# A change to a kernel

A Trainium2 kernel in Tile. Each change is traced through the code before it is run; then its result is given, and at the end why.

## The reference

~~~python
import numpy as np
import jax
import jax.numpy as jnp
def _softmax(x, axis=-1):
    return jax.nn.softmax(x, axis=axis)
def _gelu(x):
    return jax.nn.gelu(x, approximate=True)
def _silu(x):
    return jax.nn.silu(x)
def _sigmoid(x):
    return jax.nn.sigmoid(x)
def _layernorm(x, axis=-1, eps=1e-05):
    m = jnp.mean(x, axis=axis, keepdims=True)
    v = jnp.var(x, axis=axis, keepdims=True)
    return (x - m) / jnp.sqrt(v + eps)
def _scatter_add(tgt, idx, src, axis=0):
    return tgt.at[idx].add(src)
def _segment_sum(src, seg, n):
    return jax.ops.segment_sum(src, seg, n)
kernel_name = 'mk_gnn_resnorm_d1_gnn_r8_658456'
def setup_inputs(seed: int=0):
    np.random.seed(seed)
    _w = jnp.asarray
    def _rec_inputs():
        import jax
        import jax.numpy as jnp
        _gk = jax.random.key(seed)
        x = -0.0005121 + 1.001 * jax.random.normal(jax.random.fold_in(_gk, 1), (12500, 64), jnp.float32)
        src = jax.random.randint(jax.random.fold_in(_gk, 2), (400000,), 0, 12500, jnp.int32)
        dst = jnp.minimum((12500 * jax.random.uniform(jax.random.fold_in(_gk, 3), (400000,)) ** 2.0).astype(jnp.int32), 99999)
        _o = jnp.argsort(dst, stable=True)
        src = src[_o]
        dst = dst[_o]
        edge_attr_64 = -9.77346e-05 + 0.999888 * jax.random.normal(jax.random.fold_in(_gk, 12), (400000, 64), jnp.float32)
        return (x, src, dst, edge_attr_64)
    x, src, dst, edge_attr_64 = _rec_inputs()
    def _L0_gnn_setup():
        import jax, jax.numpy as jnp
        import numpy as np
        N_NODES = 6250
        N_EDGES = 100000
        NDIM_IN = 64
        EDIM = 64
        NDIM_OUT = 64
        key = jax.random.key(seed)
        ks = jax.random.split(key, 8)
        def xav(k, shape):
            fan_in, fan_out = (shape[0], shape[-1])
            std = np.sqrt(2.0) * np.sqrt(2.0 / (fan_in + fan_out))
            return jax.random.normal(k, shape, dtype=jnp.float32) * std
        return {'nfeats': jax.random.normal(ks[0], (N_NODES, NDIM_IN), dtype=jnp.float32), 'efeats': jax.random.normal(ks[1], (N_EDGES, EDIM), dtype=jnp.float32), 'W_ne': xav(ks[2], (NDIM_IN + EDIM, NDIM_OUT)), 'W_attn': xav(ks[3], (2 * NDIM_IN + EDIM, 1)), 'b_attn': jnp.zeros((1,), dtype=jnp.float32), 'W_out': xav(ks[4], (NDIM_IN + NDIM_OUT, NDIM_OUT)), 'src': jax.random.randint(ks[5], (N_EDGES,), 0, N_NODES, dtype=jnp.int64 if jax.config.jax_enable_x64 else jnp.int32), 'dst': jax.random.randint(ks[6], (N_EDGES,), 0, N_NODES, dtype=jnp.int64 if jax.config.jax_enable_x64 else jnp.int32)}
    _L0_gnn_all = _L0_gnn_setup()
    _L0_gnn_in = {k: v for k, v in _L0_gnn_all.items() if k in ('W_ne', 'W_attn', 'b_attn', 'W_out')}
    del _L0_gnn_all
    return {'x': x, 'src': src, 'dst': dst, 'edge_attr_64': edge_attr_64, 'L0_gnn_W_ne': _L0_gnn_in['W_ne'], 'L0_gnn_W_attn': _L0_gnn_in['W_attn'], 'L0_gnn_b_attn': _L0_gnn_in['b_attn'], 'L0_gnn_W_out': _L0_gnn_in['W_out']}
def reference(x, src, dst, edge_attr_64, L0_gnn_W_ne, L0_gnn_W_attn, L0_gnn_b_attn, L0_gnn_W_out):
    import jax
    import jax.numpy as jnp
    def _L0_gnn_ref(nfeats, efeats, W_ne, W_attn, b_attn, W_out, src, dst):
        import jax, jax.numpy as jnp
        import numpy as np
        N_NODES = 6250
        N_EDGES = 100000
        NDIM_IN = 64
        EDIM = 64
        NDIM_OUT = 64
        N = nfeats.shape[0]
        h_src = nfeats[src]
        h_dst = nfeats[dst]
        z_att = jnp.concatenate([h_src, h_dst, efeats], axis=-1)
        e = jax.nn.leaky_relu(z_att @ W_attn + b_attn, negative_slope=0.01)[:, 0]
        m = jnp.concatenate([h_src, efeats], axis=-1) @ W_ne
        emax = jax.ops.segment_max(e, dst, num_segments=N)
        ex = jnp.exp(e - emax[dst])
        denom = jax.ops.segment_sum(ex, dst, num_segments=N)
        alpha = ex / denom[dst]
        z = jax.ops.segment_sum(alpha[:, None] * m, dst, num_segments=N)
        out = jax.nn.relu(jnp.concatenate([nfeats, z], axis=-1) @ W_out)
        return out
    x = _layernorm(x + _L0_gnn_ref(x, edge_attr_64, L0_gnn_W_ne, L0_gnn_W_attn, L0_gnn_b_attn, L0_gnn_W_out, src, dst), axis=-1)
    return x
_drawn_inputs = setup_inputs
def setup_inputs(seed=0):
    import zlib
    import numpy as np
    out = dict(_drawn_inputs(seed))
    spreads = {}
    factors = {}
    for name, (base, spread) in spreads.items():
        noise = np.random.default_rng([zlib.crc32(name.encode()), seed]).standard_normal(out[name].shape)
        drawn = base * np.exp(spread * noise) if base else spread * noise
        out[name] = jnp.asarray(drawn.astype(out[name].dtype))
    for name, factor in factors.items():
        out[name] = (out[name] * factor).astype(out[name].dtype)
    return out
~~~

## The kernel

This version passes the check below. Parts that the changes do not touch are left out, as marked.

~~~python
from contextlib import ExitStack, nullcontext
import concourse.bass as bass
import concourse.tile as tile
from concourse import mybir
from concourse.bass import ds
from concourse.masks import make_identity
from concourse._compat import with_exitstack
F32 = mybir.dt.float32
I32 = mybir.dt.int32
AF = mybir.ActivationFunctionType
OP = mybir.AluOpType
AX = mybir.AxisListType
P = 128
T = 4
GE = P * T
# ... lines 16 to 21 left out
S = 48
BG = 32
BIG = 6
LOWS = 6
SG = 4
BS = 16
DO = BS + 1
# ... lines 29 to 40 stand in the diff
NOD = NODS[-1][1]
DBL = 2
HB = 4
RING = 2048
# ... lines 45 to 52 left out
def sorted_path(ctx, tc, x, dst, idx, edge, w_ne, w_attn, b_attn, w_out, out, flag):
    nc = tc.nc
    N, D = x.shape
    E = edge.shape[0]
    NB = (N + P - 1) // P
    NFULL = N // P
    TAIL = N - NFULL * P
    NG = idx.shape[0]
    REST = E - (NG - 1) * GE
    RP = REST // T
    assert REST == P and NG % BG
    within = "a destination is a node"
    const = ctx.enter_context(tc.tile_pool(name="const", bufs=1))
    dram = ctx.enter_context(tc.tile_pool(name="dram", bufs=1, space=bass.MemoryType.DRAM))
# ... lines 67 to 74 left out
    DG = sum(ROUNDS)
    BD = max(ROUNDS)
    assert DO + BD <= BG
    begins = [sum(ROUNDS[:d]) for d in range(DB + 1)]
    left = NG - DG - sum(sizes)
    while left > 0:
        sizes.insert(0, min(left, BS))
        left -= sizes[0]
    starts = [DG + sum(sizes[:k]) for k in range(len(sizes))]
    def width(g):
        q = min(1.0, (g + 1) / NG)
        return min(S, int(42 * q + 7) // 4 * 4)
    widths = [width(b0 + G) for b0, G in zip(starts, sizes)]
    NK = len(sizes)
    chunk_sizes = [n for n, many in CHUNKS for _ in range(many)]
    chunk_ends = {sum(chunk_sizes[:c + 1]): n for c, n in enumerate(chunk_sizes)}
    assert HC * ND == P and HC * D <= 512 and sum(chunk_sizes) == DG == NODS[-1][0]
    def nodes_of(g):
        return next(n for upto, n in NODS if g < upto)
    def each_of(g):
        return next(n for upto, n in EACHS if g < upto)
# ... lines 96 to 100 left out
    edges_ = sorted({*begins, *(upto for upto, _ in NODS), *(upto for upto, _ in EACHS)})
    spans = list(zip(edges_, edges_[1:]))
# ... lines 103 to 117 left out
    wins = [dram.tile([P, S], F32, name=f"wins{k}") for k in range((NG + P - 1) // P)]
# ... lines 119 to 133 left out
    places = const.tile([P, NB * NOD], I16, name="places")
    nc.gpsimd.iota(places, pattern=[[1, NB * NOD]], base=0, channel_multiplier=0,
                   allow_small_or_imprecise_dtypes=True)
    s_src = const.tile([P, NB], F32, name="s_src")
    low, place = (const.tile([P, T, DG], F32, name=n) for n in ("low", "place"))
    high, slot_ = (const.tile([P, T, DG], BF16, name=n) for n in ("high", "slot_"))
# ... lines 140 to 150 left out
    counts = const.tile([P, NB, ND], F32, name="counts")
# ... lines 152 to 159 left out
    feats = loop.enter_context(tc.tile_pool(name="feats", bufs=ZB))
    tiny = loop.enter_context(tc.tile_pool(name="tiny", bufs=2))
    psum = loop.enter_context(tc.tile_pool(name="psum", bufs=2, space=bass.MemoryType.PSUM))
    def cut(bank, *widths):
        at, out_ = 0, []
        for w in widths:
            out_.append(bank[:, at:at + w])
            at += w
        assert at <= 512
        return out_
    fixed = psum.tile([P, 512], F32, name="fixed", bufs=1)
    slots, w_edge, alpha, win, ysum, scrap = cut(fixed, S, D, T * BG, SG * S, SG * T, 8)
    w_edge = w_edge.unsqueeze(1)
    alpha0 = alpha
    alpha = alpha.rearrange("p (t g) -> p t g", t=T)
    win = win.rearrange("p (g s) -> p g s", g=SG)
    ysum = ysum.rearrange("p (g t) -> p g t", g=SG)
    soft = psum.tile([P, 512], F32, name="soft", bufs=1)
# ... lines 178 to 189 stand in the diff
        for a, b in zip(begins, begins[1:]):
            nc.sync.dma_start(out=srcs[:, a:b], in_=idx[a:b].rearrange("g p c -> p g c"))
        return srcs
    def dense_limits():
        fit = pre.tile([P, 2, DG], F32, name="fit", bufs=1)
        at = 0
        for upto, n in NODS:
            nc.gpsimd.memset(fit[:, 0, at:upto], 1.0 - n)
            nc.gpsimd.memset(fit[:, 1, at:upto], -float(min(FIT, n)))
# ... lines 199 to 205 stand in the diff
        nc.scalar.activation(ends_, srcs[:, :, T:2 * T].rearrange("p g t -> p t g"), AF.Copy)
        nc.vector.tensor_scalar(parted[0], ids_, 7, None, op0=OP.logical_shift_right)
        nc.scalar.activation(high, parted[0], AF.Copy)
        nc.vector.tensor_scalar(parted[1], ids_, P - 1, None, op0=OP.bitwise_and)
        nc.scalar.activation(low, parted[1], AF.Copy)
        def wide(a):
            return a.unsqueeze(1).to_broadcast([P, T, DG])
        nc.vector.tensor_tensor(slot_, ends_, wide(d0b[:, 0:DG]), op=OP.subtract)
        nc.vector.tensor_tensor(ends_, slot_, wide(fit[:, 0]), op=OP.add)
        nc.vector.tensor_reduce(fars[:, NK:NK + 1], ends_, axis=AX.XY, op=OP.max)
        nc.vector.tensor_tensor(place, high, wide(fit[:, 1]), op=OP.mult)
        nc.vector.tensor_tensor(place, place, slot_, op=OP.subtract)
# ... lines 218 to 225 stand in the diff
        srcs = chunks.tile([P, BS, 2 * T], I32, name="srcs", bufs=3)
        last = g0 + G == NG
        if last:
            nc.vector.memset(srcs, 0)
            nc.sync.dma_start(out=srcs[0:RP, G - 1], in_=idx[NG - 1, P - RP:P])
        for a in range(0, G - last, SG if k == 0 else G):
            b = min(a + (SG if k == 0 else G), G - last)
            nc.sync.dma_start(out=srcs[:, a:b], in_=idx[g0 + a:g0 + b].rearrange("g p c -> p g c"))
        return srcs
    def as_floats(k, srcs):
        G = sizes[k]
        nc.scalar.activation(pp[:, :, 0:G], srcs[:, 0:G, T:2 * T].rearrange("p g t -> p t g"), AF.Copy)
    def slots_of(k):
        g0, G = starts[k], sizes[k]
        drel = chunks.tile([P, T, BG], F32, name="drel", bufs=3)
        nc.vector.tensor_tensor(drel[:, :, 0:G], pp[:, :, 0:G],
                                d0b[:, g0:g0 + G].unsqueeze(1).to_broadcast([P, T, G]), op=OP.subtract)
# ... lines 243 to 248 left out
    def in_turn(loads):
        ahead_ = None
        for load in loads:
            if ahead_ is not None:
                tc.add_manual_dep(load.ins, ahead_.name,
                                  mybir.DependencyInfo(mybir.DependencyClass.Sync, mybir.DependencyReason.DATA),
# ... lines 255 to 261 stand in the diff
                                      "(g p t) f -> p g (t f)", p=P, t=T))
                for a in range(0, whole, HALF))
        if whole < n:
            nc.sync.dma_start(out=ze[0:RP, n - 1],
                              in_=edge[E - REST:E, :].rearrange("(p t) f -> p t f", t=T))
        return ze
    issued = []
    def gather(g0, n, srcs, b0, plain):
        zx = feats.tile([P, SG, T, EW + D], F32, name="zx")
        for g in range(n):
            for t in range(T):
                r = RP if g0 + g == NG - 1 else P
                at = srcs[0:r, g0 + g - b0, t:t + 1]
                issued.append(nc.gpsimd.indirect_dma_start(
                    out=zx[0:r, g, t, 1:EW] if plain else zx[0:r, g, t, 0:EW], out_offset=None,
                    in_=x[:, :] if plain else table[:, :],
                    in_offset=bass.IndirectOffsetOnAxis(ap=at, axis=0)).ins)
# ... lines 279 to 284 left out
    def ahead_of(g0, n, b0):
        Sk = widths[starts.index(b0)]
        ze = early.pop(g0) if g0 in early else edges(g0, n)
        wrow = tiny.tile([P, SG, S], F32, name="wrow")[:, :, 0:Sk]
        for k in range(g0 // P, (g0 + n - 1) // P + 1):
            a, b1 = max(g0, k * P), min(g0 + n, (k + 1) * P)
            by = nc.sync if b0 > DG else nc.scalar
            by.dma_start(out=wrow[:, a - g0:b1 - g0, :],
                              in_=wins[k][a - k * P:b1 - k * P, 0:Sk].unsqueeze(0).to_broadcast([P, b1 - a, Sk]))
        fetched[g0] = ze, wrow
    def rows_of(g0, n):
        assert g0 + n < NG or n == 1
        return RP if g0 + n == NG else P
    def scores(g0, n, zx, drel, b0, plain):
# ... lines 299 to 301 left out
        ze, wrow = fetched.pop(g0)
        nc.scalar.activation(win[0:r, 0:n, 0:Sk], wrow[0:r, 0:n, :], AF.Copy)
        nc.scalar.activation(zx[0:r, 0:n, :, EW:EW + D], ze[0:r, 0:n], AF.Copy)
# ... lines 305 to 318 left out
        at = pr[:, :, :, 0:Sk]
# ... lines 320 to 325 left out
    def dense_edges(g0, n, name, by_group):
# ... lines 327 to 334 left out
        else:
            def one(g):
                at = (to[:, g // 2 * 2 * T:(g // 2 * 2 + 2) * T].rearrange("p (t g) f -> p t g f", g=2)[:, :, g % 2, :]
# ... lines 338 to 355 left out
        nc.scalar.activation(flat_, row, AF.Square, bias=p_col)
        nc.scalar.activation(flat_, flat_, AF.Relu, scale=-1.0, bias=1.0)
        return hot
    def spare():
        return psum.tile([P, SG, P], F32, name="pg", bufs=4).rearrange("p a b -> p (a b)")
# ... lines 361 to 365 left out
    def look_rows(g0, n, loads):
        ed, wrow = loads
        many = nodes_of(g0)
        assert many == nodes_of(g0 + n - 1)
        pr = feats.tile([P, SG, T, D], F32, name="pr", bufs=1)
        total = tiny.tile([P, 2, EACH, T], F32, name="total")[:, :, 0:n]
        nc.vector.tensor_tensor(pr[:, 0:n], ed[:, 0:n], w_edge.unsqueeze(1).to_broadcast([P, n, T, D]), op=OP.mult)
        nc.vector.tensor_reduce(total[:, 0], pr[:, 0:n], axis=AX.X, op=OP.add)
        at = pr[:, 0].rearrange("p t f -> p (t f)")[:, 0:n * T * many].rearrange("p (g t n) -> p g t n", g=n, n=many)
        nc.vector.tensor_tensor(at, slots[:, 0:many].unsqueeze(1).unsqueeze(1).to_broadcast([P, n, T, many]),
                                slot_[:, :, g0:g0 + n].rearrange("p t g -> p g t").unsqueeze(3).to_broadcast([P, n, T, many]),
                                op=OP.is_equal)
        nc.vector.tensor_tensor(at, at, wrow[:, 0:n].unsqueeze(2).to_broadcast([P, n, T, many]), op=OP.mult)
        nc.vector.tensor_reduce(total[:, 1], at, axis=AX.X, op=OP.add)
        y0 = kept_at(g0)
        nc.vector.tensor_tensor(y_dense[:, :, y0:y0 + n].rearrange("p t g -> p g t"), total[:, 0], total[:, 1], op=OP.add)
    def look_scores(g, found):
        pr = feats.tile([P, SG, T, D], F32, name="pr", bufs=1)
        hits = pr.rearrange("p g t f -> p (g t f)")[:, 0:T * NB].rearrange("p (t h) -> p t h", t=T)
        nc.vector.tensor_tensor(hits, count_[:, 0:NB].unsqueeze(1).to_broadcast([P, T, NB]),
                                high[:, :, g:g + 1].to_broadcast([P, T, NB]), op=OP.is_equal)
# ... lines 387 to 391 left out
    def dense_counts(g):
        highs, lows = [], []
        wide = NB * min(FIT, nodes_of(g))
        for t in range(T):
            hi = big().rearrange("l p t -> l (p t)")[:, 0:wide]
            nc.scalar.activation(hi, places[:, 0:wide], AF.Square, bias=place[:, t, g:g + 1])
            nc.scalar.activation(hi, hi, AF.Relu, scale=-1.0, bias=1.0)
            lows.append(work.tile([P, P], F32, name="lows", bufs=LOWS))
            nc.vector.tensor_scalar(lows[t], count_, low[:, t, g:g + 1], kept[:, t, kept_at(g):kept_at(g) + 1],
                                    op0=OP.is_equal, op1=OP.mult)
            highs.append(hi)
# ... lines 403 to 415 stand in the diff
            rel[0:1, g:g + 1], engines=(EngineType.DVE,), min_val=0, max_val=ND - nodes_of(g),
            skip_runtime_bounds_check_because=within)
# ... lines 418 to 426 stand in the diff
            skip_runtime_bounds_check_because=within)
        at = counts[:, :, ds(vs[0], 1)]
        nc.vector.tensor_scalar(at, at, fac, None, op0=OP.mult)
    def dense_weights(g0, n):
        many = nodes_of(g0)
        w = tiny.tile([P, T * EACH * NOD], F32, name="wd", bufs=1)[:, 0:T * EACH * many]
        w = w.rearrange("p (t g n) -> p t g n", t=T, n=many)
        for j in range(n):
            nc.vector.tensor_tensor(w[:, :, j], slots[:, 0:many].unsqueeze(1).to_broadcast([P, T, many]),
                                    slot_[:, :, g0 + j:g0 + j + 1].to_broadcast([P, T, many]), op=OP.is_equal)
# ... lines 437 to 439 left out
    def node_of(g):
        _, vs = nc.values_load_multi_w_load_instructions(
            dn[0:1, g:g + 1], engines=(EngineType.DVE,), min_val=0, max_val=DN - 1,
            skip_runtime_bounds_check_because=within)
        return vs[0]
    def edge_products(g0, n, ep, w, bank_):
        many = nodes_of(g0)
        z = bank_[:, T * NB:T * NB + (n + n % 2) * many].rearrange("p (g n) -> p g n", n=many)
        flat_ = ep.rearrange("p a f -> p (a f)")
        for h in range(0, n, 2):
            of = flat_[:, h * T * D:min(h + 2, EACH) * T * D]
# ... lines 451 to 454 left out
            for i, (rows_, cols) in enumerate(steps):
                nc.tensor.matmul(z[:, h:h + 2], rows_, cols, start=(i == 0), stop=(i + 1 == len(steps)), skip_group_check=True)
        return g0, n, z
    def edge_sum(g0, n, z):
        for c in range(n + n % 2):
            of = slice(c % 2 * D, (c % 2 + 1) * D)
            at = acce[of, ds(node_of(g0 + min(c, n - 1)), nodes_of(g0))]
            nc.vector.tensor_tensor(at, at, z[of, c, :], op=OP.add)
    def node_products(g0):
        pairs = psum.tile([P, SG, P], F32, name="pg", bufs=4).rearrange("p a b -> p (a b)")
        for h0 in range(0, NB, HC):
            m = min(HC, NB - h0)
            nc.tensor.matmul(pairs[0:m * ND, 0:m * D], counts[:, h0:h0 + m, :].rearrange("l h n -> l (h n)"),
                             xall[:, h0:h0 + m, 1:EW], start=(h0 == 0), stop=(h0 + m == NB), skip_group_check=True)
# ... lines 469 to 483 left out
    def node_sum(g0, z):
        at = accd[0:D, ds(node_of(g0), ND)]
        nc.vector.tensor_tensor(at, at, z, op=OP.add)
# ... lines 487 to 498 left out
    def neighbours(k, d=None):
        g0, G = starts[k], sizes[k]
# ... lines 501 to 506 left out
        for to, g0, n in rows_:
            for h in range(HQ):
# ... lines 509 to 513 left out
                if n > r0:
                    at = dst[(g0 + r0) * GE + h * P - 1:(g0 + r0) * GE + h * P]
# ... lines 516 to 528 left out
        nc.scalar.activation(same, step, AF.Relu, bias=1.0)
# ... lines 530 to 533 left out
        nc.scalar.activation(mask, pen, AF.Relu, bias=1.0)
# ... lines 535 to 687 left out
    def add_in(g0, n, pg, b0, fac):
        Sk = widths[starts.index(b0)]
        _, vs = nc.values_load_multi_w_load_instructions(
# ... lines 691 to 699 left out
    before = ExitStack()
# ... lines 701 to 717 left out
    for c0 in range(0, NB, CB):
# ... lines 719 to 728 left out
        xts.append(xt)
# ... lines 730 to 733 left out
    nc.sync.dma_start(out=meet, in_=dst[DG * GE - 1:DG * GE + 1].unsqueeze(0))
    sd = pre.tile([P, NB], F32, name="sd", bufs=1)
    NW = len(wins)
    d0p = pre.tile([P, NW], I32, name="d0p", bufs=1)
    wks = [counts.rearrange("p h n -> p (h n)")[:, k * S:(k + 1) * S] for k in range(NW)]
    nc.scalar.activation(w_dst, attn[:, D:2 * D], AF.Copy)
    nc.scalar.activation(w_src, attn[:, 0:D], AF.Copy)
# ... lines 741 to 743 left out
    with before:
        def window(k):
            nc.gpsimd.indirect_dma_start(
                out=wks[k], out_offset=None, in_=sdflat.rearrange("(r s) -> r s", s=S),
                in_offset=bass.IndirectOffsetOnAxis(ap=d0p[:, k:k + 1], axis=1))
        def dots(c0, c1, by, to):
            prod = pre.tile([P, 2 * CB, D], F32, name="prod")
            n = c1 - c0
            nc.vector.tensor_tensor(prod[:, :n, :], xall[:, c0:c1, 1:EW],
                                    by.unsqueeze(1).to_broadcast([P, n, D]), op=OP.mult)
# ... lines 754 to 758 left out
        nc.scalar.dma_start(out=sdflat[NB * P:SD].unsqueeze(0), in_=zero)
        nc.sync.dma_start(out=d0p[:, 0:NW - 1], in_=dst[0:(NW - 1) * P * GE].rearrange("(k p e) -> p k e", p=P, e=GE)[:, :, 0])
        nc.sync.dma_start(out=d0p[0:NG - (NW - 1) * P, NW - 1:NW],
                          in_=dst[(NW - 1) * P * GE:E].rearrange("(e o) -> e o", o=1)[0:E - (NW - 1) * P * GE:GE, :])
        with tc.manual_schedule(engines={EngineType.DVE, EngineType.Pool, EngineType.Activation, EngineType.PE, EngineType.SP}):
            lots0 = [(g0, SG) for g0 in range(DG, DG + sizes[0], SG)]
            ahead = [gather(g0, n, lists[0], DG, True) for g0, n in lots0[:2]]
            for c0 in range(0, NB, CB):
                dots(c0, min(c0 + CB, NB), w_dst, sd[:, c0:min(c0 + CB, NB)])
            nc.vector.tensor_scalar(sd, sd, b_col, None, op0=OP.add)
            psd = psum.tile([P, SG, P], F32, name="pg", bufs=4)[0:NB, 0, :]
            nc.tensor.transpose(psd, sd, ident)
            sdt = pre.tile([NB, P], F32, name="sdt", bufs=1)
# ... lines 772 to 778 stand in the diff
                dots(c0, c1, w_src, xall[:, c0:c1, 0])
                nc.sync.dma_start(
                    out=table[c0 * P:c1 * P, :].rearrange("(b p) f -> p b f", p=P),
                    in_=xall[:, c0:c1, :])
            pwt = psum.tile([P, SG, P], F32, name="pg", bufs=4)
# ... lines 784 to 793 left out
            for g0 in range(0, NG, 3 * P):
                n = min(3 * P, NG - g0)
                pb = psum.tile([P, SG, P], F32, name="pg", bufs=4).rearrange("p k n -> p (k n)")
                nc.tensor.matmul(pb[:, :n], ones_row, d0f[:, g0:g0 + n], start=True, stop=True)
                nc.scalar.activation(d0b[:, g0:g0 + n], pb[:, :n], AF.Copy)
            nc.vector.tensor_scalar(dn, d0f[:, 0:DG + 1], float(DN - 1), None, op0=OP.min)
            relf = pre.tile([1, DG], F32, name="relf", bufs=1)
            at = 0
            for n, many in CHUNKS:
                chunked = [a.rearrange("o (c g) -> o c g", g=n) for a in (relf[:, at:at + n * many], d0f[:, at:at + n * many])]
                nc.vector.tensor_tensor(chunked[0], chunked[1], chunked[1][:, :, 0:1].to_broadcast([1, many, n]), op=OP.subtract)
                at += n * many
            room = pre.tile([1, DG], F32, name="room", bufs=1)
            for a, b in spans:
                nc.vector.memset(room[:, a:b], float(ND - nodes_of(a)))
            over_ = pre.tile([1, DG], F32, name="over_", bufs=1)
            nc.vector.tensor_tensor(over_, relf, room, op=OP.subtract)
            nc.vector.tensor_reduce(fars[0:1, NK + len(spans):NK + len(spans) + 1], over_, axis=AX.X, op=OP.max)
            nc.vector.tensor_tensor(relf, relf, room, op=OP.min)
            nc.vector.tensor_scalar(rel, relf, 0.0, None, op0=OP.max)
            nc.vector.tensor_scalar(d0i, d0i, RING - 1, None, op0=OP.bitwise_and)
            window(0)
            ahead += [gather(g0, n, lists[0], DG, True) for g0, n in lots0[2:]]
            for k in range(1, NW):
                window(k)
            nc.scalar.activation(s_src, xall[:, :, 0], AF.Copy)
            nc.scalar.activation(count_, places[:, 0:P], AF.Copy)
            parted_row = pre.tile([DG, P, T], I32, name="parted_row", bufs=1)
            nc.vector.tensor_scalar(parted_row, ids[:, :, 0:T], P - 1, None, op0=OP.bitwise_and)
            low_row = pre.tile([DG, P, T], BF16, name="low_row", bufs=1)
            nc.scalar.activation(low_row, parted_row, AF.Copy)
# ... lines 825 to 828 left out
            nc.vector.tensor_tensor(of_next[:, 2:3], of_next[:, 2:3], of_next[:, 3:4], op=OP.is_equal)
# ... lines 830 to 832 left out
            nc.vector.tensor_scalar(earlies[:, NK + 2:NK + 3], d0b[:, DG:DG + 1], -1.0, float(DN - 1), op0=OP.mult, op1=OP.add)
        last_of_front = nc.vector.memset(scrap_row, 0.0).ins
    work = loop.enter_context(tc.tile_pool(name="work", bufs=2))
# ... lines 836 to 838 left out
    def late_of(k):
        nc.vector.tensor_scalar(lates[:, k:k + 1], d0b[:, starts[k] + sizes[k] - 1:starts[k] + sizes[k]],
                                float(S - RING - zeroed[-1] * P), None, op0=OP.add)
    def raised():
# ... lines 843 to 848 left out
        pbad = psum.tile([P, SG, P], F32, name="pg", bufs=4)[0:1, 0, 0:4]
# ... lines 850 to 872 left out
    def x_part(c0, xtt, po, opens):
        for j in range(0, size_of(c0), 2):
            nc.tensor.matmul(po[:, j:j + 2, :], xtt[:, j // 2, :], twice, start=opens and j == 0, stop=False,
                             skip_group_check=True)
# ... lines 877 to 884 left out
    def behind_front(c0, po):
        unwrap(c0)
        for j in range(size_of(c0)):
            nc.tensor.matmul(po[:, j, :], sums_of(c0, j), both, start=False, stop=True,
                             skip_group_check=True)
        return c0, po
    def finish2(c0, xtt):
# ... lines 892 to 895 left out
        for j in range(n):
            nc.tensor.matmul(po[:, j, :], sums_of(c0, j), both, start=False, stop=bool(c0), skip_group_check=True)
            if not c0:
                nc.tensor.matmul(po[:, j, :], acce[:, j * P:(j + 1) * P], edge_both, start=False, stop=True,
                                 skip_group_check=True)
# ... lines 901 to 934 left out
    due = [[] for _ in sizes]
    k = 0
    for c0 in (DBL, *range(NBC, NB, NBC)):
        share = min(1.0, (c0 + size_of(c0)) * P / N) ** 0.5
        need = E * share + LATE * (E * share * (1.0 - share)) ** 0.5 + GE / 4
        while k + 1 < len(sizes) and starts[k + 1] * GE < need:
            k += 1
        due[k].append(c0)
    with loop:
        carry = None
        done = []
        lots = [[(g0, min(SG, b0 + G - g0)) for g0 in range(b0, b0 + G, SG)] for b0, G in zip(starts, sizes)]
# ... lines 947 to 951 left out
        def add_up(most=SG * BG):
            while sums and most:
# ... lines 954 to 960 left out
        def some_products():
            if later:
                k, g0, n, zx, w, b0, fac, g, pg = later[0]
                pg = bank(k) if pg is None else pg
                upto = min(n, g + SG // 2)
                products(k, pg, zx, w, range(g, upto), n=n if g == 0 else None)
                later[0][7:] = [upto, pg]
                if upto == n:
                    later.pop(0)
                    behind.append((g0, n, pg, b0, fac))
        looks, counting, open_counts = list(range(DG)), [], []
# ... lines 972 to 980 stand in the diff
            for n in range(4):
                next(steps)
                between_(n)
            try:
                next(steps)
                assert False
            except StopIteration as end:
                return end.value
        with tc.manual_schedule(engines={EngineType.PE, EngineType.DVE, EngineType.Activation, EngineType.SP, EngineType.Pool}):
            ready, turns = {}, []
            resting, batch_looks, batch_counts = None, [], []
            for k in range(2):
                as_floats(k, lists[k])
                ready[k] = slots_of(k)
            about = between(0)
            at_ends(*about)
            nc.scalar.dma_start(out=wins[0], in_=wks[0])
            ahead_of(*flat[0])
            turned_x, ready_x, open_ = finish0(DBL), None, None
            block0 = edges_of = chunk_of = opened = fac_d = summed = shared = None
            for k, G in enumerate(sizes):
                b0 = starts[k]
                final = k + 1 == len(sizes)
                srcs, drel = lists.pop(k), ready.pop(k)
                more = k + 2 < len(sizes)
                if more:
# ... lines 1007 to 1013 stand in the diff
                    resting = at_rest.pop(0) if at_rest and joined is None and len(alike(list(counting))) == len(counting) else None
                    assert resting is None or resting + 1 < DB or cleaned[-1] >= 2 * NBC
                if k + 1 < len(sizes):
# ... lines 1017 to 1020 left out
                for i, (g0, n) in enumerate(lots[k]):
                    if g0 in follows:
                        ahead_of(*follows[g0])
                    if k and i == 0 and batch_looks:
                        loads = look_loads(batch_looks[0], len(batch_looks))
                        rows_ahead = [look_row(batch_looks[0])]
                    if joined is not None and i == 0:
                        nc.scalar.activation(yraw[:, :, DO:DO + ROUNDS[joined]], y_dense[:, :, kept_at(begins[joined]):kept_at(begins[joined]) + ROUNDS[joined]], AF.Copy)
                    if k == 0 and i == len(lots[k]) - 1:
                        for j in range(1, NW):
                            m = min(P, NG - j * P)
                            nc.sync.dma_start(out=wins[j][0:m, :], in_=wks[j][0:m])
                    hot = scores(g0, n, tiles[i], drel, b0, k == 0)
                    if i == 0:
                        if chunk_of is not None:
                            opened = node_products(chunk_of)
                        if edges_of or batch_looks or chunk_of is not None:
# ... lines 1038 to 1040 left out
                    parts.append((g0, n, tiles[i], hot))
                    if k and i == 1 and (batch_looks or batch_counts or joined is not None):
                        add_up()
                    if k and i < min(2, len(batch_looks)):
                        turns.append(look_turn(rows_ahead.pop(0)))
                        if i + 1 < len(batch_looks):
                            rows_ahead.append(look_row(batch_looks[i + 1]))
                    if k and i == 1 and batch_looks:
                        seen.append((batch_looks[0], look_products(turns.pop(0), shared)))
                    if k == 1 and i == 1:
# ... lines 1051 to 1058 stand in the diff
                        finish3(*open_)
                        open_ = None
                    if i == 0:
                        about = lines_of(*about)
                        if turned_x:
                            ready_x, turned_x = finish1(*turned_x), None
                        if due[k] and not final:
                            nc.vector.tensor_scalar(earlies[:, k:k + 1], d0b[:, starts[k + 1]:starts[k + 1] + 1],
                                                    -float((due[k][-1] + size_of(due[k][-1])) * P), None, op0=OP.add)
# ... lines 1068 to 1072 left out
                    if resolved_at is not None and not looks and not counting and not batch_counts and k >= resolved_at + 1:
# ... lines 1074 to 1080 left out
                    if final and i == 1:
                        assert block0 == ()
# ... lines 1083 to 1086 left out
                        assert NB - NBC // 2 <= c0 < NB
                        x1 = finish1(*finish0(c0))
                        fronts.append(front(*x1, pps[:, 3 * P:512].rearrange("p (j d) -> p j d", d=D), False))
                node_z = None
                def dense_step(n):
# ... lines 1092 to 1099 left out
                    if n in (0, 3):
                        while open_counts:
                            dense_sum(*open_counts.pop(0))
                    if n > 1 and behind:
                        sums.append(behind.pop(0))
                    add_up(1)
                    for _ in range(2 if n == 0 else 1):
# ... lines 1107 to 1114 left out
                    if n + 1 < len(batch_looks):
                        if n:
                            turns.append(look_turn(rows_ahead.pop(0)))
                            if n + 2 < len(batch_looks):
# ... lines 1119 to 1125 stand in the diff
                    at = node_of(fac_at[0])
                    for a1 in (accd[:, ds(at, 1)], acce[:, ds(at, 1)]):
                        nc.vector.tensor_scalar(a1, a1, fac_d, None, op0=OP.mult)
                    fac_d = None
                if joined is not None:
                    d, dense_carry = joined, carry_d
                    nc.scalar.activation(kept[:, :, kept_at(begins[d]):kept_at(begins[d]) + ROUNDS[d]], alpha[:, :, DO:DO + ROUNDS[d]], AF.Copy)
                    if joint is not None:
                        assert fac_d is None
# ... lines 1135 to 1138 left out
                while later:
# ... lines 1140 to 1143 left out
                assert not seen and (not final or not open_counts)
                sums.extend(behind)
                behind.clear()
                if final:
                    for i, (g0, n, zx, w) in enumerate(lasts):
                        pg = bank(k)
                        products(k, pg, zx, w, range(n), rows_of(g0, n), n)
                        sums.append((g0, n, pg, b0, fac if i == 0 else None))
# ... lines 1152 to 1154 left out
                if batch_counts:
                    edges_of = (batch_counts[0], len(batch_counts), rows_again,
                                dense_weights(batch_counts[0], len(batch_counts)))
                    if batch_counts[-1] + 1 in chunk_ends:
                        chunk_of = batch_counts[-1] + 1 - chunk_ends[batch_counts[-1] + 1]
# ... lines 1160 to 1162 left out
                if done and ready_x:
                    assert done.pop(0) == ready_x[0]
# ... lines 1165 to 1189 left out
def general_path(ctx, tc, x, dst, idx, edge, w_ne, w_attn, b_attn, w_out, out):
    nc = tc.nc
    N, D = x.shape
    E = edge.shape[0]
    NB = (N + P - 1) // P
    NFULL = N // P
    TAIL = N - NFULL * P
    NG = idx.shape[0]
# ... lines 1198 to 1200 left out
    const = ctx.enter_context(tc.tile_pool(name="const", bufs=1))
    dram = ctx.enter_context(tc.tile_pool(name="dram", bufs=1, space=bass.MemoryType.DRAM))
# ... lines 1203 to 1234 left out
    with tc.tile_pool(name="pre", bufs=2) as pre:
# ... lines 1236 to 1262 left out
    with tc.tile_pool(name="rng", bufs=1) as rng, \
            tc.tile_pool(name="rngp", bufs=1, space=bass.MemoryType.PSUM) as rngp:
# ... lines 1265 to 1288 left out
        hi = rng.tile([P, 1], F32, name="hi")
        nc.vector.tensor_scalar(lo, part, float(P), None, op0=OP.mult)
# ... lines 1291 to 1296 left out
        nc.vector.tensor_scalar(met, pmin, hi, None, op0=OP.is_le)
# ... lines 1298 to 1331 left out
    work = ctx.enter_context(tc.tile_pool(name="work", bufs=2))
    tiny = ctx.enter_context(tc.tile_pool(name="tiny", bufs=4))
# ... lines 1334 to 1369 left out
        nc.scalar.activation(pen, pd, AF.Abs, bias=negslot, scale=FAR)
# ... lines 1371 to 1379 left out
    def maxima(b, pd, pen, psc):
# ... lines 1381 to 1391 left out
        bias = tiny.tile([P, 3], F32, name="bias")
        nc.vector.tensor_scalar(bias, sb, top, None, op0=OP.subtract)
        nc.vector.tensor_copy(sb[:, 2:3], top)
        nc.scalar.activation(pd, m, AF.Exp, bias=bias[:, 0:1])
        low = work.tile([P, T, P], F32, name="low")
        nc.scalar.activation(low, m, AF.Exp, bias=bias[:, 1:2], scale=SLOPE)
# ... lines 1398 to 1417 left out
    with tc.tile_pool(name="psum", bufs=2, space=bass.MemoryType.PSUM) as psum:
# ... lines 1419 to 1446 left out
    with tc.tile_pool(name="fin", bufs=2) as fin, \
            tc.tile_pool(name="finp", bufs=2, space=bass.MemoryType.PSUM) as finp:
# ... lines 1449 to 1537 left out
def kernel(x, src, dst, edge_attr_64, L0_gnn_W_ne, L0_gnn_W_attn, L0_gnn_b_attn, L0_gnn_W_out):
# ... lines 1539 to 1554 left out
    for name, a in arrays.items():
        a = np.ascontiguousarray(a)
        maps[f"in_{name}_dram"] = a
        args.append(nc.dram_tensor(f"in_{name}_dram", a.shape, mybir.dt.from_np(a.dtype),
                                   kind="ExternalInput").ap())
    args.append(nc.dram_tensor("out_0_dram", arrays["x"].shape, F32, kind="ExternalOutput").ap())
# ... lines 1561 to 1564 left out
~~~

## The check

Each version is built for the chip and then run in the instruction-level simulator with its race detector on. The run must end, and the outputs must be finite and agree with the reference within bounds. A version can fail by a data race, a semaphore race, a deadlock, NaN or inf, wrong values, a read of memory that it has not written, or a refusal by the build. The simulator fills memory that was never written with NaN and refuses most reads of bytes that still belong to an earlier tile. Tile gives a tile its slot at its first write; tiles of one tag take their slots in the order in which the code first writes them, while other ready work may be reordered; a deadlock over slots is found when the kernel is built.

## Change 1, to the kernel above

~~~diff
--- before.py
+++ after.py
@@ -29,12 +29,12 @@
 HQ = 4
 EW = 65
 ZB = 8
-ROUNDS = (12, 12, 12, 12, 12, 12, 12, 12, 8)
+ROUNDS = (12, 12, 12, 12, 12, 12, 12, 12, 12, 12)
 DB = len(ROUNDS)
-EACHS = ((104, 3),)
-EACH = EACHS[0][1]
-CHUNKS = ((36, 1), (12, 2), (6, 1), (9, 1), (6, 4), (5, 1))
-NODS = ((18, 2), (36, 3), (60, 4), (87, 5), (104, 6))
+EACHS = ((84, 4), (120, 3))
+EACH = max(n for _, n in EACHS)
+CHUNKS = ((36, 1), (12, 2), (8, 3), (6, 6))
+NODS = ((16, 2), (36, 3), (60, 4), (87, 5), (108, 6), (120, 7))
 FIT = 5
 ND = 32
 HC = 4
@@ -178,12 +178,12 @@
     yraw, ev, scan1, scan2 = cut(soft, T * BG, P, P, P)
     yraw = yraw.rearrange("p (t g) -> p t g", t=T)
     lines = psum.tile([P, 512], F32, name="lines", bufs=1)
-    ends, ini, pp, w_src = cut(lines, 2 * P, 8, T * BS, D)
+    ends, ini, pp, w_src, seventh = cut(lines, 2 * P, 8, T * BS, D, NB)
     pp = pp.rearrange("p (t g) -> p t g", t=T)
     ends = ends[0:1].rearrange("o (k i) -> o k i", k=2)
     pps = psum.tile([P, 512], F32, name="pps", bufs=1)
     pens, sixth, count_ = cut(pps, 2 * P, P, P)
-    sixth, w_dst = sixth[:, 0:NB], sixth[:, 0:D]
+    more_nodes, w_dst = (sixth[:, 0:NB], seventh), sixth[:, 0:D]
     pens = pens[0:1].rearrange("o (k i) -> o k i", k=2)
     def dense_list():
         srcs = pre.tile([P, DG, 2 * T], I32, name="dense_srcs", bufs=1)
@@ -199,7 +199,7 @@
             at = upto
         return fit
     def dense_places(srcs, fit):
-        assert max(n for _, n in NODS) <= FIT + 1
+        assert max(n for _, n in NODS) <= FIT + len(more_nodes)
         ids_ = srcs[:, :, 0:T].rearrange("p g t -> p t g")
         parted = [pre.tile([P, T, DG], I32, name="parted") for _ in range(2)]
         ends_ = pre.tile([P, T, DG], F32, name="ends_", bufs=1)
@@ -218,8 +218,9 @@
         for a, b in spans:
             if nodes_of(a) > FIT:
                 moved = pre.tile([P, T, b - a], F32, name="moved", bufs=1)
-                nc.vector.tensor_scalar(moved, high[:, :, a:b], FIT - 1.0, -float(FIT * (NB - 1)), op0=OP.mult, op1=OP.add)
-                nc.vector.scalar_tensor_tensor(moved, slot_[:, :, a:b], float(FIT), moved, op0=OP.is_equal, op1=OP.mult)
+                nc.vector.tensor_scalar(moved, slot_[:, :, a:b], 1.0 - NB, None, op0=OP.mult)
+                nc.vector.scalar_tensor_tensor(moved, high[:, :, a:b], FIT - 1.0, moved, op0=OP.mult, op1=OP.add)
+                nc.vector.scalar_tensor_tensor(moved, slot_[:, :, a:b], FIT - 0.5, moved, op0=OP.is_ge, op1=OP.mult)
                 nc.vector.tensor_tensor(place[:, :, a:b], place[:, :, a:b], moved, op=OP.add)
     def listed(k):
         g0, G = starts[k], sizes[k]
@@ -255,7 +256,7 @@
                                   reason="one large load in flight")
             ahead_ = load.ins
     def edges(g0, n):
-        ze = feats.tile([P, SG, T, D], F32, name="ze", bufs=3)
+        ze = feats.tile([P, SG, T, D], F32, name="ze", bufs=2)
         whole = min(n, NG - 1 - g0)
         in_turn(nc.sync.dma_start(out=ze[:, a:min(a + HALF, whole)].rearrange("p g t f -> p g (t f)"),
                                   in_=edge[(g0 + a) * GE:(g0 + min(a + HALF, whole)) * GE, :].rearrange(
@@ -403,13 +404,14 @@
         to = psum.tile([P, SG, P], F32, name="pg", bufs=4).rearrange("p a b -> p (a b)")[:, 0:wide]
         for t in range(T):
             nc.tensor.matmul(to, lows[t], highs[t], start=(t == 0), stop=(t == T - 1))
-        if nodes_of(g) > FIT:
+        for j in range(nodes_of(g) - FIT):
+            at = wide + j * NB
             hi = big().rearrange("l p t -> l (p t)")[:, 0:T * NB].rearrange("l (t h) -> l t h", t=T)
             for t in range(T):
-                nc.scalar.activation(hi[:, t], places[:, wide:wide + NB], AF.Square, bias=place[:, t, g:g + 1])
+                nc.scalar.activation(hi[:, t], places[:, at:at + NB], AF.Square, bias=place[:, t, g:g + 1])
             nc.scalar.activation(hi, hi, AF.Relu, scale=-1.0, bias=1.0)
             for t in range(T):
-                nc.tensor.matmul(sixth, lows[t], hi[:, t], start=(t == 0), stop=(t == T - 1), skip_group_check=True)
+                nc.tensor.matmul(more_nodes[j], lows[t], hi[:, t], start=(t == 0), stop=(t == T - 1), skip_group_check=True)
         return g, to
     def dense_sum(g, to):
         _, vs = nc.values_load_multi_w_load_instructions(
@@ -418,9 +420,9 @@
         n = min(FIT, nodes_of(g))
         at = counts[:, :, ds(vs[0], n)]
         nc.vector.tensor_tensor(at, at, to.rearrange("p (h n) -> p h n", n=n), op=OP.add)
-        if nodes_of(g) > FIT:
-            at = counts[:, :, ds(vs[0] + FIT, 1)]
-            nc.vector.tensor_tensor(at, at, sixth.unsqueeze(2), op=OP.add)
+        for j in range(nodes_of(g) - FIT):
+            at = counts[:, :, ds(vs[0] + FIT + j, 1)]
+            nc.vector.tensor_tensor(at, at, more_nodes[j].unsqueeze(2), op=OP.add)
     def dense_keep(g, fac):
         _, vs = nc.values_load_multi_w_load_instructions(
             rel[0:1, g:g + 1], engines=(EngineType.DVE,), min_val=0, max_val=ND - nodes_of(g),
@@ -772,7 +774,7 @@
             nc.vector.tensor_copy(sdt, psd)
             nc.scalar.dma_start(out=sdflat[0:NB * P].rearrange("(b p) -> b p", p=P), in_=sdt)
             neighbours(0)
-            for g0, n in lots0[:3]:
+            for g0, n in lots0[:2]:
                 early[g0] = edges(g0, n)
             for c0 in range(0, NB, 2 * CB):
                 c1 = min(c0 + 2 * CB, NB)
@@ -972,9 +974,9 @@
         seen, dense_carry, resolved_at, at_rest = [], None, None, []
         joined = None
         loads = rows_again = None
-        def alike(todo):
+        def alike(todo, ends_=chunk_ends):
             n = 0
-            while n < min(each_of(todo[0]) if todo else 0, len(todo)) and not (n and todo[n] in edges_) and not (n and todo[n] in chunk_ends):
+            while n < min(each_of(todo[0]) if todo else 0, len(todo)) and not (n and todo[n] in edges_) and not (n and todo[n] in ends_):
                 n += 1
             return [todo.pop(0) for _ in range(n)]
         def drawn(steps, between_):
@@ -1007,7 +1009,7 @@
                     lists[k + 2] = listed(k + 2)
                 if k:
                     joined = resting
-                    batch_looks = alike(looks)
+                    batch_looks = alike(looks, ())
                     batch_counts = alike(counting)
                     if batch_looks and batch_looks[-1] + 1 in begins:
                         at_rest.append(round_of(batch_looks[-1]))
@@ -1051,8 +1053,9 @@
                         nc.vector.memset(counts, 0.0)
                     if k and i == 2 and batch_looks:
                         look_rows(batch_looks[0], len(batch_looks), loads)
-                    if k and i == 1 and batch_counts:
-                        open_counts.append(dense_counts(batch_counts[0]))
+                    if k and i in (1, 2):
+                        for g in batch_counts[i - 1:i] if i == 1 or len(batch_counts) > 3 else ():
+                            open_counts.append(dense_counts(g))
                     if i == 3 and batch_counts:
                         rows_again = dense_edges(batch_counts[0], len(batch_counts), "ep", False)
                     if open_ and i == (0 if final or chunk_of is not None else 1):
@@ -1119,7 +1122,7 @@
                                 rows_ahead.append(look_row(batch_looks[n + 2]))
                         seen.append((batch_looks[n + 1], look_products(turns.pop(0), spare())))
                     if n > 1:
-                        for g in batch_counts[1:2] if n == 2 else batch_counts[2:]:
+                        for g in batch_counts[-2:-1] if n == 2 and len(batch_counts) > 2 else batch_counts[1:][-1:] if n == 3 else ():
                             open_counts.append(dense_counts(g))
                 fac, joint, carry, carry_d = drawn(softmax(k, about, carry, joined, dense_carry if joined is not None else None), dense_step)
                 if fac_d is not None and k > fac_at[1]:
~~~

### Trace

1. Hunks in order.
 - Constants: `ROUNDS` becomes ten rounds of 12, so DG goes 104 -> 120. `EACHS` has 4 below 84 and 3 after, so EACH is 4. `CHUNKS` and `NODS` change, and NOD is 7.
 - PSUM `lines` gains `seventh` (NB columns); `more_nodes = (sixth, seventh)`.
 - `dense_places`: a wider assert and a new `moved` formula.
 - `edges`: tag `ze` bufs 3 -> 2.
 - `dense_counts` and `dense_sum`: loops over j into `more_nodes[j]`.
 - Early loads: `lots0[:2]`.
 - `alike` takes `ends_`; looks pass `()`.
 - Dense count calls move to i = 1, 2 and n = 2, 3 (tags `lows`, `pg`, `big`).

2. Sizes. E = 400000 gives NG = 782, REST = 128, RP = 32, NB = 98. The chunks sum to 36 + 24 + 24 + 36 = 120, equal to DG and `NODS[-1][0]`. `DO + BD` = 17 + 12 = 29 <= 32. `lines` holds 256 + 8 + 64 + 64 + 98 = 490 <= 512. `T*BG` is unchanged. DG = 120 also fits the partition axis of `parted_row` and `low_row`. These asserts close.

3. Do batches still match the chunk ends? Round edges are multiples of 12, with further edges 16, 36, 60, 84, 87, 108. Batches are 0-3, 4-7, 8-11, 12-15 and so on up to 80-83, then 84-86, 87-89, up to 117-119. Chunk ends are 36, 48, 60, 68, 76, 84, 90, 96, 102, 108, 114, 120. Each falls on a batch end: 68 = 64+4, 76 = 72+4, 90 = 87+3. `batch_counts[-1] + 1 in chunk_ends` is therefore met for each. Looks cut with `()` give the same batches. Closed.

4. New `moved`. Before it, place = -(min(FIT,n)*high + slot). For slot = 5+j the wanted column is `at + high` with at = 5*NB + j*NB, so place must be -((5+j)*NB + high). The difference is 4*high + slot - slot*NB. The code forms slot*(1-NB), adds high*(FIT-1), then masks with slot >= 4.5. With high = 3 and slot = 6: -(15+6) + 12 - 582 = -591, and 6*98 + 3 = 591. Slots 0 to 4 get 0. `places` holds 7*98 = 686 columns, and the seventh slice is 588:686, inside. All these values are exact in fp32, and the operands are two SBUF tensors on VectorE. Closed.

5. `seventh` and `sixth` hold one group each. Can a second dense_counts overwrite them before dense_sum? Groups with more than 5 nodes start at 87, where batches have 3. At i = 1: b[0]. At i = 2 nothing, since `len(batch_counts) > 3` is false. n = 0 drains. n = 2: `[-2:-1]` is b[1]. n = 3 drains first, then b[2]. The old schedule is the same for three: b[0], b[1], `[2:]`. Whether b[2] is drained before the next i = 1 lies in left-out lines. The old kernel already has batches of 3 in 87 to 104 using `sixth` under that same timing, and `dense_sum` now reads `seventh` in the same call, so the drain that served `sixth` serves both.

6. Coverage by length. Four: i=1 b[0], i=2 b[1], n=2 b[2], n=3 b[3]. Three: as in step 5. Two: b[0], then `[1:][-1:]` = b[1]. One: b[0] only. No group is lost or counted twice.

7. has_written bits. `seventh` matmuls with start at t = 0 clear bits in the whole `lines` bank. The four t matmuls of one j run with nothing between them on TensorE, and `sixth` sits in another bank, so neither group breaks the other. An accumulation into `ends` held open across a `dense_step` would be cut; the lines that write `ends` are left out. Data is not cleared by the flag (the Trainium skill, PSUM), so finished values of `pp` and `ends` stay.

8. Slots of `pg`, bufs = 4. For a batch of four, two `to` banks are open from i = 2 to n = 0, where there was one. The kernel also holds a bank for the lot being summed, and `shared`. `add_up()` at i = 1 empties `sums` before the first. Four live banks can be reached, and a fifth request whose release comes later in order on the same engine would be a deadlock. The bank users between i = 2 and n = 0 are partly left out, so this stays open. `lows` with 6 slots: each call writes 4 and its matmuls follow in the same call, so the extra call only waits. `big` has 6 slots: 4 highs plus one per j, at most 6, released by matmuls already issued.

9. `ze` with two slots. `ahead_of(*flat[0])` pops the first early load; at i = 0 `follows` fetches the next. A lot's `ze` is last read in its own `scores`, before the fetch of the lot after next if `follows` is one ahead. Its table is left out. The early list was cut to 2 to match, so no early tile waits on a slot before the loop. Closed for the printed part.

10. EACH = 4 with n = 3 is a new combination. In `edge_products`, h = 2 gives `of = flat_[:, 512:1024]`, where it was 512:768, so the fourth group's part of `ep` is inside the slice and unwritten in this batch. `edge_sum` for c = 3 uses `min(c, n - 1)`, so an odd last group is spread over both halves of partitions by t pairs. The steps that pick columns from `of` are left out. If they choose by `n`, only the first 256 are read. z columns: 392 + 4*7 = 420 <= 512. The other uses fit: `at` in look_rows needs at most 4*4*5 = 80 or 3*4*7 = 84 of 256, and `pr` has SG = 4 groups.

11. Node ranges. Group g starts near node 0.02048*g*g. Chunk 114-119: 290 - 266 = 24, against ND - 7 = 25. Chunk 48-59: 24 against 28. A group at 119 spans about 4.9 nodes, 7 allowed. At DG = 120 the start is about node 295, where 104 gave about 221. Block 0 takes `acce[:, j * P:(j + 1) * P]` for its own blocks, and DBL = 2 puts 256 as the first node of the next block. Dense nodes past 256 would miss that sum if nothing guarded them. The guard is `earlies[:, NK+2:NK+3]` = DN - 1 - d0b[DG]. DN is left out. If it bounds the nodes at block 0, the flag is raised and `general_path` supplies the result; a DN above 295 would need an unseen term.

12. Space. `ze` gives back 4096 bytes. `low` and `place` grow 256 each, `high` and `slot_` 128 each, `places` 196, and some pre tiles a few hundred each. The `dense_edges` tiles gain one group of 1024 bytes per buffer. The total cannot be formed, but the growth is of the order of what was freed.

13. Weighing. The printed arithmetic, batches, chunks, bank widths and count coverage agree. Open risks, in the order met: a `pg` slot cycle at build from the second open count bank (possible), the odd batch inside a 4-group `ep` tile (possible), and dense nodes past 256 (guarded by a flag). The riskiest new access is `seventh` in the `lines` bank, closed by one group being open at a time in groups of three and by the drain at n = 0 and n = 3. No printed line carries a failure, so a pass is forecast with moderate confidence.

Verdict before the run: it passes the check (chance of passing: 64 in 100).

### Result

The version produced NaN or inf.

~~~text
NonfiniteError: wins1_88 has 6144 nan elements, 100%
~~~

## Trying a fix

The message names DRAM tile `wins[1]`: the elements read are 100% NaN, so no write preceded the read. `ahead_of` selects window `g0 // P`. Only `wins[0]` is filled before the loop; the others are filled at the last lot of batch 0, after that lot's `follows` fetch. With DG = 104 a first batch of at most 16 ends by group 120. The longer `ROUNDS` moves DG to 120, so lots 120 and 124 use window 0 but group 128 needs window 1. With `follows` likely one lot ahead and a batch longer than two lots, that fetch precedes the fill. A repair must fill every window the first batch or its next fetch can reach. Filling them beside `wins[0]` suffices: `window(k)` has gathered all `wks` by then.

~~~diff
--- before.py
+++ after.py
@@ -997,5 +997,7 @@
             about = between(0)
             at_ends(*about)
-            nc.scalar.dma_start(out=wins[0], in_=wks[0])
+            near_wins = (DG + sizes[0] + SG - 1) // P + 1
+            for j in range(near_wins):
+                nc.scalar.dma_start(out=wins[j], in_=wks[j])
             ahead_of(*flat[0])
             turned_x, ready_x, open_ = finish0(DBL), None, None
@@ -1030,5 +1032,5 @@
                         nc.scalar.activation(yraw[:, :, DO:DO + ROUNDS[joined]], y_dense[:, :, kept_at(begins[joined]):kept_at(begins[joined]) + ROUNDS[joined]], AF.Copy)
                     if k == 0 and i == len(lots[k]) - 1:
-                        for j in range(1, NW):
+                        for j in range(near_wins, NW):
                             m = min(P, NG - j * P)
                             nc.sync.dma_start(out=wins[j][0:m, :], in_=wks[j][0:m])
~~~

For a first batch of 9 to 16 groups, `near_wins` is 2, and `wins[1]` is full before any fetch. Its 128 rows exist because NG is 782. The source was gathered earlier in program order, and `counts` is first cleared in batch 1, so no cycle or overwritten source is visible. No tile is added. The risks the NaN may have hidden remain: the odd batch in a four-group `ep`, and the `pg` slots. Chance of passing: 73 in 100.

The patched version passed the check.

The run confirms that filling `wins[1]` beside `wins[0]` cures the fault in the simulator; the patched version was not run on a chip. No part of the change is lost, but `nc.scalar` must now await the `window(1)` result before the first `ahead_of`, giving up some freedom. The copy could also stand just ahead of the fetch of group 128. The batch length and `follows` distance were guessed, since their lines are left out; the pass does show that `near_wins` was above 1, because at 1 the patch changes nothing. The `pg` slots were not a risk that the NaN could hide: a deadlock over slots is found when the kernel is built, and the version that gave the NaN had been built.

## Why change 1 failed

The deciding rule is Tile's: the order in which the code writes the accesses fixes which write a read sees, so a copy written below a load can only be ordered behind it. Before the change, a first batch of at most BS groups and the next lot's fetch stayed within group 123, inside window 0. On a chip the load would fetch whatever the DRAM tile held (not run).

The trace in hindsight. Step 9 visited `ahead_of` but checked only the `ze` slots. It never took up the `wrow` load beside it, whose source index is `g0 // P`. Step 2 recomputed DG = 120 without moving `starts`, and no step listed the uses that depend on DG through `starts`. Step 13's "No printed line carries a failure" was false: the `wins[0]` copy, the `ahead_of` load and the last-lot copy are all printed.

The printed code gave enough suspicion. The 662 groups after DG, against 678 before, differ by exactly BS, so the first batch likely keeps its size and moves 16 groups up. `lots0[:3]` in the original suggests three lots or more, hence group 128.

Step 13 wrongly named `seventh` the riskiest access. The `pg` cycle that step 8 left open was already ruled out by the build of the changed version. The four-group `ep` slice of step 10 and the nodes past 256 of step 11 are in the patched version unchanged and failed nothing in that simulator run. That settles nothing about a chip.

To carry over. When a change moves the group at which a phase starts, recompute each `g // P` table index at the new first batch and its prefetches, and check that the copy filling that entry is written before the first load. Pay attention to literals such as `wins[0]` that encoded the old start.
